# A change to a kernel

A Trainium2 kernel in Tile. Each change is traced through the code before it is run; then its result is given, and at the end why.

## The inputs

The reference program's inputs, by name, type and shape:

~~~text
x: float32 [2, 1024, 256]
cond_2048: float32 [2, 512]
cond_1024: float32 [2, 256]
mask_BxS_ik0: int32 [2, 1024]
mask_BxS_ff1: float32 [2, 1024]
L0_cond_ln_g: float32 [256]
L0_cond_ln_b: float32 [256]
L0_cond_ada_w: float32 [768, 512]
L0_cond_ada_b: float32 [768]
L0_cond_in_proj_w: float32 [1024, 256]
L0_cond_conv_w: float32 [512, 4]
L0_cond_conv_b: float32 [512]
L0_cond_x_proj_w: float32 [96, 512]
L0_cond_dt_proj_w: float32 [512, 64]
L0_cond_dt_proj_b: float32 [512]
L0_cond_A_log: float32 [512, 16]
L0_cond_D_param: float32 [512]
L0_cond_out_proj_w: float32 [256, 512]
L1_cond_norm1_g: float32 [256]
L1_cond_norm1_b: float32 [256]
L1_cond_norm2_g: float32 [256]
L1_cond_norm2_b: float32 [256]
L1_cond_Wx: float32 [512, 256]
L1_cond_bx: float32 [512]
L1_cond_Wz: float32 [512, 256]
L1_cond_bz: float32 [512]
L1_cond_Wf: float32 [256, 512]
L1_cond_bf: float32 [256]
L1_cond_Wada: float32 [768, 512]
L1_cond_bada: float32 [768]
L1_cond_Wc1: float32 [512, 512]
L1_cond_bc1: float32 [512]
L1_cond_Wc2: float32 [512, 512]
L1_cond_bc2: float32 [512]
L1_cond_Wdbc1: float32 [96, 512]
L1_cond_Wdt1: float32 [512, 64]
L1_cond_bdt1: float32 [512]
L1_cond_Alog1: float32 [512, 16]
L1_cond_Dp1: float32 [512]
L1_cond_Wdbc2: float32 [96, 512]
L1_cond_Wdt2: float32 [512, 64]
L1_cond_bdt2: float32 [512]
L1_cond_Alog2: float32 [512, 16]
L1_cond_Dp2: float32 [512]
L2_cond_norm_scale: float32 [256]
L2_cond_norm_bias: float32 [256]
L2_cond_Wq: float32 [256, 256]
L2_cond_bq: float32 [256]
L2_cond_Wk: float32 [256, 256]
L2_cond_bk: float32 [256]
L2_cond_Wv: float32 [256, 256]
L2_cond_bv: float32 [256]
L2_cond_film_emb_W: float32 [512, 512]
L2_cond_film_emb_b: float32 [512]
L2_cond_film_norm_scale: float32 [256]
L2_cond_film_norm_bias: float32 [256]
L2_cond_film_out_W: float32 [256, 256]
L2_cond_film_out_b: float32 [256]
L3_cond_norm_w: float32 [256]
L3_cond_norm_b: float32 [256]
L3_cond_q_w: float32 [256, 256]
L3_cond_q_b: float32 [256]
L3_cond_k_w: float32 [256, 256]
L3_cond_k_b: float32 [256]
L3_cond_v_w: float32 [256, 256]
L3_cond_v_b: float32 [256]
L3_cond_emb_w: float32 [512, 512]
L3_cond_emb_b: float32 [512]
L3_cond_sb_norm_w: float32 [256]
L3_cond_sb_norm_b: float32 [256]
L3_cond_out_w: float32 [256, 256]
L3_cond_out_b: float32 [256]
~~~

## The kernel

This version passes the check below. Parts that the changes do not touch are left out, as marked.

~~~python
from contextlib import ExitStack
import concourse.bass as bass
import concourse.tile as tile
from concourse import mybir
from concourse._compat import with_exitstack
from concourse.bass import ts
from concourse.bass_utils import run_bass_kernel_spmd
from concourse.masks import make_identity
F32 = mybir.dt.float32
I32 = mybir.dt.int32
AF = mybir.ActivationFunctionType
ALU = mybir.AluOpType
AX = mybir.AxisListType
B, T, D, DI, N, R = 2, 1024, 256, 512, 16, 64
H, DH = 16, 16
P = 128
NT = T // P
NS, DS = 4, 32
NK = N // NS
EPS = 1e-5
NEG = -1e30
RATES = (1750, 1750, 1000, 1100, 1250, 1250)
RATES3 = (640, 400)
_COLS = {}
_NCOLS = 0
for _name, _n in (
    ("ln_g0", 2), ("ln_b0", 2), ("ada_b0", 4), ("conv_w", 16), ("conv_b", 4),
    ("dt_b0", 4), ("D0", 4), ("Alog0", 64),
    ("n2g", 2), ("n2b", 2), ("bx", 4), ("bz", 4), ("bc1", 4), ("bc2", 4),
    ("dt_b1", 4), ("dt_b2", 4), ("D1", 4), ("D2", 4), ("Alog1", 64), ("Alog2", 64),
    ("ng2", 2), ("nb2", 2), ("bk2", 2), ("bv2", 2), ("emb_b2", 4), ("fg2", 2), ("fb2", 2),
    ("ng3", 2), ("nb3", 2), ("bq3", 4), ("bk3", 4), ("emb_b3", 4), ("fg3", 2), ("fb3", 2),
    ("mask3", 16),
):
    _COLS[_name] = (_NCOLS, _n)
    _NCOLS += _n
_ROWS = {n: i for i, n in enumerate(("bf1", "bq2", "bo2", "bv3", "bo3"))}
@with_exitstack
def kernel_body(ctx: ExitStack, tc: tile.TileContext, a: dict, out: bass.AP):
    nc = tc.nc
    const = ctx.enter_context(tc.tile_pool(name="const", bufs=1))
    wp = ctx.enter_context(tc.tile_pool(name="wp", bufs=1))
    act = ctx.enter_context(tc.tile_pool(name="act", bufs=15))
    hbp = ctx.enter_context(tc.tile_pool(name="hbp", bufs=8))
    small = ctx.enter_context(tc.tile_pool(name="small", bufs=2))
    dram = ctx.enter_context(tc.tile_pool(name="dram", bufs=1, space=bass.MemoryType.DRAM))
    home = [act]
    def abuf(shape=(P, T), dtype=F32, pool=None):
        return (pool or home[0]).tile(list(shape), dtype, tag="act", name="act_t")
    psum = []
    def wide():
        return psum[-1].tile([P, T], F32, tag="dA", name="dA_t", bufs=2)
    def bank(tag=None):
        tag = tag or mode["bank"]
        return psum[-1].tile([P, 512], F32, tag=tag, name=f"{tag}_t", bufs=banks[tag])
    banks = {"bank": 2, "ys": 2, "av": 1, "sc": 6}
    mode = {"bank": "bank", "part": False, "tail": False, "least": 640}
    def hb():
        return hbp.tile([P, T], F32, tag="hb", name="hb_t")
    def dbuf(shape, name):
        return dram.tile(list(shape), F32, tag=name, name=name)
    work, held = [0], [0]
    def mm(o, w, x, **kw):
        work[0] += x.shape[-1]
        nc.tensor.matmul(o, w, x, **kw)
    def flip(o, x):
        work[0] += P // 2
        nc.tensor.transpose(o, x, ident)
    delayed = []
    def later(slots, what):
        if mode["tail"]:
            what()
        else:
            delayed.append([slots, what])
    def flush(slots=None):
        for v in list(delayed):
            v[0] -= 1
            if slots is None or v[0] <= 0:
                delayed.remove(v)
                v[1]()
    def save(slots, to, t):
        later(slots, lambda: nc.sync.dma_start(to, t))
    cols = const.tile([P, _NCOLS], F32, tag="cols", name="cols")
    nc.sync.dma_start(cols, a["cols"])
    cT = const.tile([P, 4, B], F32, tag="cT", name="cT")
    nc.sync.dma_start(cT, a["condT"])
    mcol_i = const.tile([P, B * NT], I32, tag="mcol_i", name="mcol_i")
    nc.sync.dma_start(mcol_i, a["mask_i_cols"])
    ident = const.tile([P, P], F32, tag="ident", name="ident")
    make_identity(nc, ident)
    ones = const.tile([1, P], F32, tag="ones", name="ones")
    nc.gpsimd.memset(ones, 1.0)
    eps = const.tile([P, 1], F32, tag="eps", name="eps")
    nc.gpsimd.memset(eps, EPS)
    one = const.tile([P, 1], F32, tag="one", name="one")
    nc.gpsimd.memset(one, 1.0)
    blk = const.tile([P, P], F32, tag="blk", name="blk")
# ... lines 98 to 107 left out
    fold = const.tile([P, DS], F32, tag="fold", name="fold")
    nc.vector.tensor_reduce(fold, ident.rearrange("p (c n) -> p c n", n=NS), AX.X, ALU.add)
    keep = const.tile([P, B * NT], F32, tag="keep", name="keep")
    nc.vector.tensor_scalar(keep, mcol_i, 1.0, None, ALU.not_equal)
    def col(name, i=0, n=1):
        at, size = _COLS[name]
        assert i + n <= size
        return cols[:, at + i : at + i + n]
    def row(name):
        t = small.tile([P, D], F32, tag="row", name="row", bufs=1)
        nc.sync.dma_start(t, a["rows"][0, ts(_ROWS[name], D)].partition_broadcast(P))
        return t
    negA = []
    for i in range(3):
        t = const.tile([P, 64], F32, tag=f"negA{i}", name=f"negA{i}")
        nc.scalar.activation(t, col(f"Alog{i}", 0, 64), AF.Exp)
        nc.vector.tensor_scalar_mul(t, t, -1.0)
        negA.append(t)
    sc = const.tile([P, 4, B], F32, tag="sc", name="sc")
    nc.scalar.activation(sc, cT, AF.Silu)
    nc.scalar.preload_act_table_set("natural_log_exp_and_others")
    def small_t(shape, tag, bufs=2):
        return small.tile(list(shape), F32, tag=tag, name=tag, bufs=bufs)
    def load_k(name, width):
        tiles = []
        for k in range(4):
            t = abuf((P, width))
            nc.sync.dma_start(t, a[name][ts(k, P), :width])
            tiles.append(t)
        return tiles
    def cond_cols(w, bias, n, aff):
        o = const.tile([P, n, B], F32, tag=f"cc_{bias}", name=f"cc_{bias}")
        held[0] += 1
        ps = bank()
        for c in range(n):
            for k in range(4):
                mm(
                    ps[:, c * B : (c + 1) * B], w[k][:, ts(c, P)], sc[:, k, :],
                    start=(k == 0), stop=(k == 3),
                )
# ... lines 148 to 154 left out
    def cond_rows(w, scb, brow, at, b, name, res):
        def make():
            ps = bank()
            for k in range(4):
                mm(ps[:, :D], scb[:, k, b, :], w[k][:, at : at + D], start=(k == 0), stop=False)
            mm(ps[:, :D], ones, brow[:, at : at + D], start=False, stop=True)
            return ps
        def use(ps):
            o = const.tile([P, D], F32, tag=name, name=name)
            nc.scalar.copy(o, ps[:, :D])
            res.append(o)
        return make, use
    def affine(mod, scale_at, shift_at, g, bias, name):
        s = const.tile([P, 2, B], F32, tag=f"{name}s", name=f"{name}s")
        o = const.tile([P, 2, B], F32, tag=f"{name}o", name=f"{name}o")
        for c in range(2):
            nc.vector.tensor_scalar(
                s[:, c, :], mod[:, scale_at + c, :], 1.0, None, ALU.add
            )
            nc.vector.scalar_tensor_tensor(
                o[:, c, :], s[:, c, :], col(bias, c), mod[:, shift_at + c, :], ALU.mult, ALU.add
            )
            nc.vector.tensor_scalar(s[:, c, :], s[:, c, :], col(g, c), None, ALU.mult)
        return s, o
    def spread_cond():
        scb = abuf((P, 4, B, P))
        nc.scalar.copy(scb, sc.unsqueeze(3).to_broadcast([P, 4, B, P]))
        return scb
    cond = {"gate1": [], "s1": [], "o1": []}
    def cond_first():
        w = load_k("ada_w0", 2 * D)
        for _ in cond_cols(w, "ada_b0", 4, (2, 0, "ln_g0", "ln_b0", "aff0")):
            pass
        def gates():
            scb = spread_cond()
            brow, w = abuf((1, D)), abuf((P, 4, D))
            nc.sync.dma_start(brow, a["ada_row0"][:, 2 * D :])
            nc.sync.dma_start(
                w, a["ada_w0"][:, 2 * D :].rearrange("(k p) m -> p k m", p=P)
            )
# ... lines 195 to 203 left out
    def cond_later():
        scb = spread_cond()
        brow = abuf((1, 3 * D))
        nc.sync.dma_start(brow, a["ada_row1"])
        w = load_k("ada_w1", 3 * D)
        g1 = abuf((P, 2, D))
        nc.sync.dma_start(g1[:, 0, :], a["norm1_g"].partition_broadcast(P))
        nc.sync.dma_start(g1[:, 1, :], a["norm1_b"].partition_broadcast(P))
        yield 5 * T
        made = []
# ... lines 214 to 220 left out
        for b in range(B):
# ... lines 222 to 226 left out
            nc.gpsimd.tensor_tensor(s, s, g1[:, 0, :], ALU.mult)
            cond["s1"].append(s)
            cond["o1"].append(o)
            yield
    def cond_last():
        for i in (2, 3):
            w = load_k(f"emb_w{i}", 2 * D)
            yield 4 * T
            yield from cond_cols(
                w, f"emb_b{i}", 4, (0, 2, f"fg{i}", f"fb{i}", f"aff{i}")
            )
            yield
    def weight(name, k, width, at=0, k0=0, slots=0, tag=None):
        t = wp.tile(
            [P, k, width], F32, tag=tag or f"w{k * width}", name=f"w_{name}",
            bufs=4 if tag is None and k * width == 1024 else 1,
        )
        src = a[name].rearrange("(k p) m -> p k m", p=P)[:, k0 : k0 + k, at : at + width]
        if slots:
            save(slots, t, src)
        else:
            nc.sync.dma_start(t, src)
        return t
    def weight64(name, slots=0):
        t = wp.tile([R, DI], F32, tag="dt", name=f"w_{name}")
        if slots:
            save(slots, t, a[name])
        else:
            nc.sync.dma_start(t, a[name])
        return t
    def positions(src, i):
        return src[ts(i, 512), :].rearrange("(t p) d -> p t d", p=P)
    def pipe(*pairs):
        waiting = []
        for make, use in pairs:
            if len(waiting) == banks["bank"]:
                last = waiting.pop(0)
                last[0](last[1])
                held[0] -= 1
                if mode["part"]:
                    yield
            waiting.append((use, make()))
            held[0] += 1
            yield
        for use, ps in waiting:
            use(ps)
            held[0] -= 1
            yield
    def stats(src, mv):
        for j in range(4):
            st = small_t((P, 6), "st", 4)
            nc.vector.bn_stats(st, src[:, j, :])
            nc.vector.bn_aggr(mv[:, j, :], st)
    def root(mv):
        r = small_t((P, mv.shape[1]), "rstd", 4)
        nc.scalar.activation(r, mv[:, :, 1], AF.Ln, bias=eps)
        nc.scalar.activation(r, r, AF.Exp, scale=-0.5)
        return r
    def refine(mv, r):
        q = small_t((P, mv.shape[1]), "newt", 4)
        nc.vector.scalar_tensor_tensor(q, mv[:, :, 1], EPS, r, ALU.add, ALU.mult)
        nc.vector.tensor_tensor(q, q, r, ALU.mult)
        nc.vector.tensor_scalar(q, q, -0.5, 1.5, ALU.mult, ALU.add)
        nc.vector.tensor_tensor(r, r, q, ALU.mult)
        nc.vector.scalar_tensor_tensor(q, mv[:, :, 0], -1.0, r, ALU.mult, ALU.mult)
        return q
    def scaled(src, r, q):
        o = abuf((P, 4, D))
        for j in range(4):
            nc.scalar.activation(
                o[:, j, :], src[:, j, :], AF.Identity,
                bias=q[:, j : j + 1], scale=r[:, j : j + 1],
            )
        return o
    def normed(src, res):
        mv = small_t((P, 4 * len(src), 2), "mv", 4)
        for i, t in enumerate(src):
            stats(t, mv[:, ts(i, 4), :])
            yield
        r = root(mv)
        yield mode["least"] * 3 // 2
        q = refine(mv, r)
        yield
        for i, t in enumerate(src):
            res.append(scaled(t, r[:, ts(i, 4)], q[:, ts(i, 4)]))
            yield
    def silu(t):
        nc.scalar.activation(t, t, AF.Silu)
        nc.scalar.preload_act_table_set("natural_log_exp_and_others")
    def channels(src, dst, func, scale, bias, halves=(0, 1)):
        def turn(i, c):
            ps = bank()
            for j in range(4):
                flip(ps[:, ts(j, P)], src[halves.index(i)][:, j, ts(c, P)])
            return ps
        def take(i, c, ps):
            nc.scalar.activation(
                dst[c][:, ts(i, 512)], ps, AF.Identity, bias=bias(c), scale=scale(c)
            )
# ... lines 326 to 334 left out
    def project(w, src, m, ch, ps=None):
        ps = bank() if ps is None else ps
        n = len(src)
        for k in range(n):
            mm(
                ps, w[k // 2][:, k % 2, ts(m, P)], src[k][:, ts(ch, 512)],
                start=(k == 0), stop=(k == n - 1),
            )
        return ps
    def projected(w, src, func, bias, res, keep=True, to=None, count=None):
        def take(m, ch, ps):
            if ch == 0:
                res.append(abuf())
            kw = {} if bias is None else {"bias": bias(m)}
            nc.scalar.activation(res[-1][:, ts(ch, 512)], ps, AF.Identity, **kw)
        def leave(m):
            if func is AF.Silu:
                silu(res[-1])
            if to is not None:
                save(2, to[ts(m, P), :], res[-1])
            if not keep:
                res.pop()
            if count is not None:
                later(2, lambda: count.append(m))
        def ended(m, ch, ps):
            take(m, ch, ps)
            held[0] -= 1
            if ch == 1:
                if func is AF.Silu:
                    yield
                leave(m)
                yield
        waiting = []
        for m in range(4):
            for ch in range(2):
                if len(waiting) == banks["bank"]:
                    yield from ended(*waiting.pop(0))
                waiting.append((m, ch, project(w, src, m, ch)))
                held[0] += 1
                yield
        for v in waiting:
            yield from ended(*v)
    def by_position(w, src, t2, bias=None):
        ps = bank().rearrange("p (t d) -> p t d", t=2)
        n = len(src)
        for i in range(2):
            for k in range(n):
                mm(
                    ps[:, i, :], src[k][:, ts(2 * t2 + i, P)], w[:, k, :],
                    start=(k == 0), stop=(bias is None and k == n - 1),
                )
            if bias is not None:
                mm(ps[:, i, :], ones, bias[0:1, :], start=False, stop=True)
        return ps
    def twice(v, n=2):
        return v.unsqueeze(1).to_broadcast([P, n, D])
    def diag(v, name=None, out=None):
        t = small_t((P, P), name) if out is None else out
        nc.scalar.activation(t, ident, AF.Identity, scale=v)
        return t
    def ssm_inputs(key, u, w_xp, w_dt, dt_b, st):
        dbl = abuf((R + 2 * N, T))
        def low(ch):
            ps = bank()
            for k in range(4):
                mm(
                    ps[: R + 2 * N, :], w_xp[:, k, :], u[k][:, ts(ch, 512)],
                    start=(k == 0), stop=(k == 3),
                )
            return ps
        def take(ch, ps):
            nc.scalar.copy(dbl[:, ts(ch, 512)], ps[: R + 2 * N, :])
# ... lines 407 to 423 left out
        def high(d, ch):
            held[0] += 1
            ps = bank()
            mm(ps, w_dt[:, ts(d, P)], dbl[:R, ts(ch, 512)], start=True, stop=True)
            return ps
        def parts(d, ch, ps, dt, dtu):
            held[0] -= 1
            nc.scalar.activation(dt[:, ts(ch, 512)], ps, AF.Abs, bias=col(dt_b, d))
            if key == "00" and d == 0:
                nc.vector.tensor_scalar(
                    dtu[:, ts(ch, 512)], ps, col(dt_b, d), 0.0, ALU.add, ALU.max
                )
            else:
                nc.scalar.activation(dtu[:, ts(ch, 512)], ps, AF.Relu, bias=col(dt_b, d))
        def both(d, o, x, y, op):
            if key == "00" and d == 0:
                nc.vector.tensor_tensor(o[:, :512], x[:, :512], y[:, :512], op)
                nc.gpsimd.tensor_tensor(o[:, 512:], x[:, 512:], y[:, 512:], op)
            else:
                nc.gpsimd.tensor_tensor(o, x, y, op)
# ... lines 444 to 466 left out
    def layer0(b, st):
# ... lines 468 to 486 left out
        def smooth(m):
            nc.scalar.activation(u[m], u[m], AF.Silu)
            save(2, st["u"][ts(m, P), :], u[m])
# ... lines 490 to 508 left out
        for m in range(4 if b else 0):
# ... lines 510 to 512 left out
            def conv(ch):
                ps = bank()
                for j in range(4):
                    lag = j if ch == 0 else 0
                    mm(
                        ps[:, lag:], dg[3 - j], xin[:, 512 * ch + lag - j : 512 * ch + 512 - j],
                        start=(j == 0), stop=(j == 3),
                    )
                return ps
            def shifted(ch, ps):
                nc.scalar.activation(t[:, ts(ch, 512)], ps, AF.Identity, bias=col("conv_b", m))
# ... lines 524 to 530 left out
            save(2, st["u"][ts(m, P), :], t)
            u.append(t)
        yield from ssm_inputs(f"0{b}", u, w_xp, w_dt, "dt_b0", st)
        yield from projected(
            w_in[1:], xn, AF.Silu, None, [], False, st["g"], st["gates"]
        )
    def layer1(b, st1, st2):
        mz = []
        xn = []
        def way(i):
            return [weight(f"c{i}_w", 2, DI, 0, k) for k in (0, 2)]
        def one_way(i, st, wz):
            w_xp, w_dt = weight(f"xp_w{i}", 4, R + 2 * N, slots=2), weight64(f"dt_w{i}", 2)
            st["u"] = dbuf((DI, T), f"u{i}{b}")
            z = []
            yield from projected(
                wz, mz, AF.Identity, lambda m: col(f"bc{i}", m), z, True, st["u"]
            )
            yield from ssm_inputs(f"{i}{b}", z, w_xp, w_dt, f"dt_b{i}", st)
        def first():
            xt = yield from halves_of(x_of[1][b])
            w_z, w_x = [[weight("xz_w", 2, DI, at)] for at in (DI, 0)]
            st1["x"] = dbuf((T, D), f"x1{b}")
            skip = []
            yield from normed(xt, skip)
            for v in skip:
                nc.vector.tensor_tensor(v, v, twice(cond["s1"][b], 4), ALU.mult)
                nc.gpsimd.tensor_tensor(v, v, twice(cond["o1"][b], 4), ALU.add)
                yield
            o = []
            yield from normed(skip, o)
            for i, v in enumerate(skip):
                nc.gpsimd.tensor_tensor(v, v, twice(cond["gate1"][b], 4), ALU.mult)
                nc.gpsimd.tensor_tensor(xt[i], xt[i], v, ALU.add)
                save(3, positions(st1["x"], i), xt[i])
                yield
            xn.extend(abuf() for _ in range(2))
            yield from channels(
                o, xn, AF.Identity, lambda c: col("n2g", c), lambda c: col("n2b", c)
            )
            yield from projected(
                w_z, xn, AF.Identity, lambda m: col("bz", m), mz
            )
            wz1 = way(1)
            st2["g"] = dbuf((DI, T), f"g1{b}")
            yield from projected(
                w_x, xn, AF.Silu, lambda m: col("bx", m), [], False, st2["g"], st2["gates"]
            )
            wz2.append(way(2))
            yield from one_way(1, st1, wz1)
        def second():
            yield from one_way(2, st2, wz2[0])
        wz2 = []
        return first(), second()
    def load_src(src, bias, halves=(0, 1)):
        far = bias is not None and mode["tail"]
        xt = [abuf((P, 4, D)) for _ in halves]
        for i, t in zip(halves, xt):
            nc.sync.dma_start(t, positions(src, i))
            if far:
                nc.gpsimd.tensor_tensor(t, t, twice(bias, 4), ALU.add)
        return xt, None if far else bias
    def residual(y, w, xt, bias, dst, t2s=range(NT // 2)):
        def use(t2, ps):
            xr = xt[(t2 - t2s[0]) // 2][:, ts(t2 % 2, 2), :]
            nc.vector.tensor_tensor(xr, xr, ps, ALU.add)
            if dst is not None:
                save(2, dst[ts(t2, 2 * P), :].rearrange("(t p) d -> p t d", p=P), xr)
        return pipe(*(
            (lambda t2=t2: by_position(w, y, t2, bias), lambda ps, t2=t2: use(t2, ps))
            for t2 in t2s
        ))
    x_of = {n: [[] for _ in range(B)] for n in (1, 2, 3)}
    class Behind:
        def __init__(self):
            self.queue = []
            self.soon = []
            self.credit = 0
        def add(self, *steps):
            self.queue.extend(steps)
        def first(self, steps, slots):
            self.soon.append([slots, steps])
        def step(self):
            while self.queue or self.soon:
                if self.soon and self.soon[0][0] <= 0 and (held[0] == 0 or not self.queue):
                    self.queue.insert(0, self.soon.pop(0)[1])
                if not self.queue:
                    return 0
                at = work[0]
                try:
                    least = next(self.queue[0])
                    return max(work[0] - at, least or mode["least"])
                except StopIteration:
                    self.queue.pop(0)
            return 0
        def slot(self, columns):
            flush(1)
            for v in self.soon:
                v[0] -= 1
            self.credit = min(self.credit + columns, 2 * T)
            while (self.queue or self.soon) and self.credit > 0:
                cost = self.step()
                if not cost:
                    break
                self.credit -= cost
        def until(self, done):
            while not done():
                if delayed:
                    flush()
                    continue
                for v in self.soon:
                    v[0] = 0
                assert self.queue or self.soon
                self.step()
    behind = Behind()
    class Scan:
        def __init__(self, key, nA, Dp, rev, gate, add=None):
            self.st = {"key": key, "have": [], "gates": []}
            self.nA, self.Dp, self.rev, self.gate, self.add = nA, Dp, rev, gate, add
            self.bc = [[None] * NK, [None] * NK]
            self.sp, self.ys, self.rest = {}, {}, {}
        def load_bc(self, k):
            for w in range(2):
                t = bcp.tile([P, T], F32, tag="bc", name="bc")
                at = w * N + k * NS
                nc.sync.dma_start(
                    t,
                    self.st["bc"][at : at + NS, :].unsqueeze(0).to_broadcast([DS, NS, T]),
                )
                self.bc[w][k] = t
        def load_spread(self, c, w):
            behind.until(lambda: len(self.st["have"]) > c // 4)
            t = spread.tile([P, T], F32, tag=f"sp{w}", name=f"sp{w}")
            nc.sync.dma_start(
                t,
                self.st["dt"][w, c * DS : (c + 1) * DS, :]
                .unsqueeze(1).to_broadcast([DS, NS, T]),
            )
            self.sp[c, w] = t
        def load_rest(self, d):
            srcs = {"u": self.st["u"]}
            if self.add is not None:
                srcs["y"] = self.add.st["y"]
            self.rest[d] = {"D": diag(col(self.Dp, d), "dgD")}
            for key, src in srcs.items():
                t = fin.tile([P, T], F32, tag=f"f{key}", name=f"f{key}")
                nc.sync.dma_start(t, src[ts(d, P), :])
                self.rest[d][key] = t
        def halves(self, dram_t, d, cp):
            return [dram_t[d * P + 64 * cp : d * P + 64 * cp + 64, ts(ch, 512)] for ch in range(2)]
        def load_gate(self, d, cp):
            if self.gate:
                behind.until(lambda: len(self.st["gates"]) > d)
                t = fin.tile([P, 512], F32, tag="fg", name="fg")
                for ch, src in enumerate(self.halves(self.st["g"], d, cp)):
                    nc.sync.dma_start(t[ts(ch, 64), :], src)
                self.rest[d]["g"] = t
        def decay(self, c, k):
            dA = wide()
            at = c * NK + k
            nc.scalar.activation(dA, self.sp[c, 0], AF.Exp, scale=self.nA[:, at : at + 1])
            return dA
        def inputs(self, c, k):
            e = hb()
            nc.gpsimd.tensor_tensor(e, self.sp[c, 1], self.bc[0][k], ALU.mult)
            return e
        def tile(self, c, k, dA, e):
            far = k % 2 == 1 and c % 2 == 0
            h = e if far else dA
            if self.rev:
                nc.vector.tensor_tensor_scan(
                    h[:, ::-1], dA[:, ::-1], e[:, ::-1], 0.0, ALU.mult, ALU.add
                )
            else:
                nc.vector.tensor_tensor_scan(h, dA, e, 0.0, ALU.mult, ALU.add)
            if far:
                return lambda: nc.gpsimd.tensor_tensor(e, h, self.bc[1][k], ALU.mult)
            nc.vector.tensor_tensor(e, h, self.bc[1][k], ALU.mult)
        def begin(self, d, cp):
            self.ys[d, cp] = bank("ys")
            rest = self.rest[d]
            r = ts(cp, 64)
            for ch in range(2):
                o = self.ys[d, cp][ts(ch, 64), :]
                nc.tensor.matmul(
                    o, rest["D"][r, r], rest["u"][r, ts(ch, 512)], start=True, stop=False
                )
                if self.add is not None:
                    nc.tensor.matmul(
                        o, ident[r, r], rest["y"][r, ts(ch, 512)], start=False, stop=False
                    )
        def fold(self, d, cp, k, es):
            for ch in range(2):
                for j, e in enumerate(es):
                    at = 64 * ch + DS * j
                    nc.tensor.matmul(
                        self.ys[d, cp][at : at + DS, :], fold, e[:, ts(ch, 512)],
                        start=False, stop=(k == NK - 1),
                    )
        def finish(self, d, cp):
            t = yp.tile([P, 512], F32, tag="y", name="y")
            if self.gate:
                nc.vector.tensor_tensor(t, self.ys[d, cp], self.rest[d]["g"], ALU.mult)
            else:
                nc.scalar.copy(t, self.ys[d, cp])
            if "y" not in self.st:
                self.st["y"] = dbuf((DI, T), f"y_{self.st['key']}")
            for ch, dst in enumerate(self.halves(self.st["y"], d, cp)):
                save(1, dst, t[ts(ch, 64), :])
    def chain(scans, rates, early, mid, after):
        pairs = [
            (i, d, cp, k)
            for i in range(len(scans)) for d in range(4) for cp in range(2) for k in range(NK)
        ]
        made = {"decay": {}, "inputs": {}}
        def ahead(n, kind):
            if n < 2 * len(pairs):
                i, d, cp, k = pairs[n // 2]
                made[kind][n] = getattr(scans[i], kind)(4 * d + 2 * cp + n % 2, k)
        def fold(p):
            i, d, cp, k = pairs[p]
            if k == 0:
                scans[i].begin(d, cp)
            scans[i].fold(d, cp, k, [made["inputs"].pop(2 * p + j) for j in range(2)])
        def following(p):
            q = p - pairs[p][3] + NK
            if q < len(pairs):
                i, d, cp, _ = pairs[q]
                return scans[i], 4 * d + 2 * cp
# ... lines 760 to 773 left out
        for p, (i, d, cp, k) in enumerate(pairs):
# ... lines 775 to 794 left out
            ended = pairs[p - 3][:3] if p > 2 and k == 2 else None
            if ended and not scans[ended[0]].gate:
                scans[ended[0]].finish(*ended[1:])
            rest = s.tile(4 * d + 2 * cp, k, made["decay"].pop(2 * p), made["inputs"][2 * p])
# ... lines 799 to 805 left out
            ahead(2 * p + 2, "decay")
            if k == 2 and nxt:
                nxt[0].load_spread(nxt[1] + 1, 0)
            ahead(2 * p + 4, "inputs")
            if rest:
                rest()
            if k == 1 and nxt:
                nxt[0].load_spread(nxt[1] + 1, 1)
            behind.slot(rates[i])
            s.tile(4 * d + 2 * cp + 1, k, made["decay"].pop(2 * p + 1), made["inputs"][2 * p + 1])
            if final and i + 1 < len(scans):
                scans[i + 1].load_bc(k)
        fold(len(pairs) - 1)
        scans[-1].finish(3, 1)
        flush()
    def stylize(b, y, aff, w_o, bias, src, dst, halves=(0, 1), to=None):
# ... lines 822 to 832 left out
        )
        if to is not None:
            to.extend(xt)
    def halves_of(there):
        while not there:
            yield 2 * T
        return list(there)
    def normed_channels(there, g, bias, xn, then=lambda: None):
        xb = yield from halves_of(there)
        o = []
        yield from normed(xb, o)
        then()
        xn.extend(abuf() for _ in range(2))
        yield from channels(o, xn, AF.Identity, lambda c: col(g, c), lambda c: col(bias, c))
    def layer2(b, src, dst):
        w_qk, w_vo = [weight("w2", 2, 2 * D, 2 * i * D) for i in range(2)]
        w_k = [w_qk[:, :, D:]]
        mneg_i, mneg = abuf((P, T), I32), abuf()
        nc.sync.dma_start(mneg_i, a["mask_i"][b].partition_broadcast(P))
        xn = []
        yield from normed_channels(x_of[2][b], "ng2", "nb2", xn)
        nc.vector.tensor_scalar(mneg, mneg_i, 1.0, NEG, ALU.is_equal, ALU.mult)
        kp = [abuf((P, 4, D)) for _ in range(2)]
        for c in range(2):
            kT = abuf()
            def masked(ch, ps):
                nc.vector.scalar_tensor_tensor(
                    kT[:, ts(ch, 512)], ps, col("bk2", c), mneg[:, ts(ch, 512)],
                    ALU.add, ALU.add,
                )
# ... lines 863 to 866 left out
            mx = small_t((P, 1), "kmx")
            nc.vector.tensor_reduce(mx, kT, AX.X, ALU.max, negate=True)
            yield
            sm = small_t((P, 1), "ksm")
# ... lines 871 to 877 left out
            def turned(i):
                ps = bank()
                for j in range(4):
                    flip(ps[:, ts(j, P)], kT[:, ts(4 * i + j, P)])
                return ps
            def put(i, ps):
                nc.scalar.copy(kp[i][:, :, ts(c, P)], ps.rearrange("p (t d) -> p t d", t=4))
# ... lines 885 to 888 left out
        def kept(t2, ps):
            for i in range(2):
                t = 2 * t2 + i
                nc.vector.tensor_scalar(
                    vp[t // 4][:, t % 4, :], ps[:, i, :],
                    keep[:, b * NT + t : b * NT + t + 1], None, ALU.mult,
                )
        yield from pipe(*(
            (lambda t2=t2: by_position(w_vo[:, :, 0:D], xn, t2),
             lambda ps, t2=t2: kept(t2, ps))
            for t2 in range(NT // 2)
        ))
        r_bq2 = row("bq2")
        qT = [abuf() for _ in range(2)]
        rq = small.tile([P, NT, H], F32, tag="rq", name="rq", bufs=1)
        for t2 in range(NT // 2):
            ps = by_position(w_qk[:, :, 0:D], xn, t2)
            held[0] += 1
            yield
            pv = ps.rearrange("p t (h e) -> p (t h) e", e=DH)
            mx = small_t((P, 2 * H), "qmx")
            nc.vector.tensor_tensor(ps, ps, twice(r_bq2), ALU.add)
            nc.vector.tensor_reduce(mx, pv, AX.X, ALU.max)
            q = small_t((P, 2, D), "t2", 1)
            qv = q.rearrange("p t (h e) -> p (t h) e", e=DH)
            nc.vector.tensor_tensor(
                qv, pv, mx.unsqueeze(2).to_broadcast([P, 2 * H, DH]), ALU.subtract
            )
            held[0] -= 1
            yield
            nc.scalar.activation(q, q, AF.Exp)
            yield mode["least"] * 3 // 2
            ps = bank()
            for c in range(2):
                for i in range(2):
                    flip(ps[:, ts(2 * c + i, P)], q[:, i, ts(c, P)])
            rv = rq[:, ts(t2, 2), :].rearrange("p t h -> p (t h)")
            held[0] += 1
            nc.vector.tensor_reduce(rv, qv, AX.X, ALU.add)
            nc.vector.reciprocal(rv, rv)
            yield
            for c in range(2):
                nc.scalar.copy(qT[c][:, ts(t2, 256)], ps[:, ts(c, 256)])
            held[0] -= 1
            yield
        at = small.tile([P, 2, P], F32, tag="at", name="at", bufs=1)
        def inner(c):
            ps = bank()
            for t in range(NT):
                mm(
                    ps[:, :P], vp[t // 4][:, t % 4, ts(c, P)], kp[t // 4][:, t % 4, ts(c, P)],
                    start=(t == 0), stop=(t == NT - 1),
                )
            return ps
        yield from pipe(*(
            (lambda c=c: inner(c),
# ... lines 945 to 950 left out
        def outer(t2):
            ps = bank()
            for i in range(2):
                for c in range(2):
                    mm(
                        ps[:, ts(2 * i + c, P)], qT[c][:, ts(2 * t2 + i, P)], at[:, c, :],
                        start=True, stop=True,
                    )
            return ps
        def divided(t2, ps):
            nc.vector.tensor_tensor(
                y[t2 // 2][:, ts(t2 % 2, 2), :].rearrange("p t (h e) -> p (t h) e", e=DH),
                ps.rearrange("p (h e) -> p h e", e=DH),
                rq[:, ts(t2, 2), :].rearrange("p t h -> p (t h)").unsqueeze(2)
                .to_broadcast([P, 2 * H, DH]),
                ALU.mult,
            )
# ... lines 968 to 972 left out
    def layer3(b, st):
# ... lines 974 to 978 left out
        def zeros():
            for _ in range(NT // 2):
                v = abuf((P, 2, H, 32))
                nc.gpsimd.memset(v, 0.0)
                nc.gpsimd.memset(v[:, :, :, DH : DH + 1], 1.0)
                vs.append(v)
        yield from normed_channels(x_of[3][b], "ng3", "nb3", xn, zeros)
        mrow = abuf((4, T))
        nc.sync.dma_start(mrow, a["mask_f"][b].partition_broadcast(4))
        def masked(t2, ps):
            nc.vector.tensor_tensor(ps, ps, twice(r_bv3), ALU.add)
            for i in range(2):
                nc.scalar.activation(
                    vs[t2][:, i, :, 0:DH], ps[:, i, :].rearrange("p (h e) -> p h e", e=DH),
                    AF.Identity, scale=col("mask3", b * NT + 2 * t2 + i),
                )
            st["v"].append(vs[t2])
        yield from pipe(*(
            (lambda t2=t2: by_position(w_v, xn, t2),
             lambda ps, t2=t2: masked(t2, ps))
            for t2 in range(NT // 2)
        ))
        nc.vector.tensor_scalar(mrow, mrow, 1.0, 1e6, ALU.subtract, ALU.mult)
        for g in range(4):
            qa, ka = [abuf(pool=act if b else None) for _ in range(2)]
            def put(o, ch, bias, ps):
                nc.scalar.activation(o[:, ts(ch, 512)], ps, AF.Identity, bias=bias)
            yield from pipe(
                *((lambda ch=ch: project(w_q, xn, g, ch),
                   lambda ps, ch=ch: put(qa, ch, col("bq3", g), ps)) for ch in range(2)),
                *((lambda ch=ch: project(w_k, xn, g, ch),
                   lambda ps, ch=ch: put(ka, ch, col("bk3", g), ps)) for ch in range(2)),
            )
            save(2, ka[DH + 1 :: 32, :], mrow)
            later(2, lambda v=(qa, ka): st["qk"].append(v))
            yield
    def last(b, st, src, i):
        w_o = weight("vo_w3", 2, D, D)
        y = [abuf((P, 4, D))]
        def turn(t):
            ps = bank()
            for g in range(4):
                flip(ps[:, ts(g, P)], st["y"][g][:, ts(t, P)])
            return ps
        def divide(t, ps):
            pv = ps.rearrange("p (h e) -> p h e", e=32)
            rs = small_t((P, H, 1), "rs")
            nc.vector.reciprocal(rs, pv[:, :, DH : DH + 1])
            nc.vector.tensor_tensor(
                y[0][:, t % 4, :].rearrange("p (h e) -> p h e", e=DH),
                pv[:, :, 0:DH], rs.to_broadcast([P, H, DH]), ALU.mult,
            )
        yield from pipe(*(
            (lambda t=t: turn(t), lambda ps, t=t: divide(t, ps))
            for t in range(4 * i, 4 * i + 4)
        ))
        yield from stylize(b, y, "aff3", w_o, row("bo3"), src, out[b], (i,))
    def attention(sts, done):
        groups = [(b, g) for b in range(B) for g in range(4)]
        mx, mh = {}, {}
        def qk(n):
            b, g = groups[n]
            behind.until(lambda: len(sts[b]["qk"]) > g)
            return sts[b]["qk"][g]
        def score(n, step, j, top):
            qa, ka = qk(n)
            r = slice(32 * j, 32 * j + 32)
            at, wide_at = divmod(step, 2) if top else divmod(step, NT)[::-1]
            w, x = (qa, ka) if top else (ka, qa)
            ps = bank("sc")
            nc.tensor.matmul(
                ps, w[r, ts(at, P)], x[r, ts(wide_at, 512)], start=True, stop=True
            )
            return ps
        def top(n, step, j, ps):
            t, ch = divmod(step, 2)
            if n not in mh:
                mh[n] = small.tile([P, NT, 2, 4], F32, tag="mh", name="mh", bufs=2)
            nc.vector.tensor_reduce(mh[n][:, t, ch, j : j + 1], ps, AX.X, ALU.max)
        def maxima(n, half):
            h = slice(4 * half, 4 * half + 4)
            nc.vector.tensor_tensor(
                tops.rearrange("p t (j i) -> p t j i", i=32)[:, :, :, DH],
                mh[n][:, h, 0, :], mh[n][:, h, 1, :], ALU.max,
            )
            yield
            ps = bank("sc")
            for t in range(4):
                flip(ps[:, ts(t, P)], tops[:, t, :])
            yield
            qa = qk(n)[0]
            nc.vector.tensor_tensor(
                qa[:, ts(half, 512)], qa[:, ts(half, 512)], ps, ALU.subtract
# ... lines 1072 to 1074 left out
        nc.gpsimd.memset(tops, 0.0)
        def sums(part, n, step, es):
            b, g = groups[n]
            ch, t = divmod(step, NT)
            if t == 0 and part == 0:
                sums.av = bank("av")
            for j in range(4):
                at = (j % 2) * 512 + part * 256
                nc.tensor.matmul(
                    sums.av[32 * j : 32 * j + 32, ts(part, 256)],
                    sts[b]["v"][t // 2][:, t % 2, 4 * g + j, :], es[j // 2][:, at : at + 256],
                    start=(t == 0 and part == 0), stop=(t == NT - 1 and part == 1),
                )
            if t == NT - 1 and part == 1:
                if ch == 0:
                    sts[b]["y"].append(abuf())
                nc.vector.tensor_copy(sts[b]["y"][-1][:, ts(ch, 512)], sums.av)
        late = None
        half1 = None
        for n in range(-1, len(groups)):
            has_e, has_m = n >= 0, n + 1 < len(groups)
            rate = RATES3[max(n, 0) // 4]
            half0 = None
            for step in range(2 * NT):
                if half1 is not None:
                    next(half1)
                if step == 9 and has_m:
                    half0 = maxima(n + 1, 0)
                if half0 is not None and step < 12:
                    next(half0)
                es = [hb() for _ in range(2)] if has_e else None
                for part in range(2):
                    e = [2 * part, 2 * part + 1]
                    m = [2 - 2 * part, 3 - 2 * part]
                    if not has_m:
                        e, m = (range(4), []) if part == 0 else ([], [])
                    if not has_e:
                        e, m = ([], range(4)) if part == 0 else ([], [])
                    made = []
                    for i in range(4):
                        for js, kind in ((e, False), (m, True)):
                            if i < len(js):
                                ps = score(n + 1 if kind else n, step, js[i], kind)
                                made.append((kind, js[i], ps))
                    for kind, j, ps in made:
                        if kind:
                            top(n + 1, step, j, ps)
                        else:
                            nc.scalar.activation(
                                es[j // 2][:, ts(j % 2, 512)], ps, AF.Exp
                            )
                    if late is not None:
                        sums(part, *late)
                        if part == 1 and late[0] % 4 == 3 and late[1] == NT - 1:
                            done(late[0] // 4, 0)
                        if part == 1:
                            late = None
                    behind.slot(rate)
                if has_e:
                    late = (n, step, es)
                if step == 2:
                    half1 = None
            if has_m:
                half1 = maxima(n + 1, 1)
            if n in (3, 7):
                for part in range(2):
                    sums(part, *late)
                late = None
                done(n // 4, 1)
        mode.update(bank="sc", part=False)
        while behind.queue or behind.soon:
            behind.slot(2 * T)
    x2 = [dbuf((T, D), f"x2{b}") for b in range(B)]
    x3 = [dbuf((T, D), f"x3{b}") for b in range(B)]
    ctx.enter_context(tc.manual_schedule())
    sts = [{"v": [], "qk": [], "y": []} for _ in range(B)]
    with ExitStack() as s:
        bcp, spread, fin, yp = [
            s.enter_context(tc.tile_pool(name=n, bufs=k))
            for n, k in (("bcp", 8), ("spread", 3), ("fin", 1), ("yp", 2))
        ]
        psum.append(s.enter_context(tc.tile_pool(name="psS", bufs=1, space=bass.MemoryType.PSUM)))
        s00 = Scan("00", negA[0], "D0", False, True)
        s01 = Scan("01", negA[0], "D0", False, True)
        s10 = Scan("10", negA[1], "D1", False, False)
        s20 = Scan("20", negA[2], "D2", True, True, s10)
        s11 = Scan("11", negA[1], "D1", False, False)
        s21 = Scan("21", negA[2], "D2", True, True, s11)
        p00, p01 = layer0(0, s00.st), layer0(1, s01.st)
        p10, p20 = layer1(0, s10.st, s20.st)
        p11, p21 = layer1(1, s11.st, s21.st)
        class Closing:
            def __init__(self, name, gate, b, st, src, dst, n, bias=None):
                self.name, self.gate, self.b, self.st = name, gate, b, st
                self.src, self.dst, self.n, self.bias = src, dst, n, bias
            def early(self):
                gate = cond[self.gate][self.b]
                self.w = weight(self.name, 4, D, tag="wout")
                self.row = self.bias and row(self.bias)
                nc.gpsimd.tensor_tensor(self.w, self.w, twice(gate, 4), ALU.mult)
                if self.bias:
                    nc.gpsimd.tensor_tensor(self.row, self.row, gate, ALU.mult)
            def mid(self):
                self.y = [abuf() for _ in range(4)]
                for d in range(3):
                    nc.sync.dma_start(self.y[d], self.st["y"][ts(d, P), :])
                self.res = load_src(self.src(), self.row)
            def after(self):
                there = []
                def load():
                    nc.sync.dma_start(self.y[3], self.st["y"][3 * P :, :])
                    there.append(1)
                def steps():
                    while not there:
                        yield 2 * T
                    yield from residual(self.y, self.w, *self.res, self.dst)
                    x_of[self.n][self.b].extend(self.res[0])
                later(3, load)
                behind.first(steps(), 5)
        outs = [
            Closing("out_w0", "gate0", b, s0.st, lambda b=b: a["x"][b], None, 1)
            for b, s0 in enumerate((s00, s01))
        ] + [
            Closing("f_w", "gate1", b, s2.st, lambda s1=s1: s1.st["x"], x2[b], 2, "bf1")
            for b, (s1, s2) in enumerate(((s10, s20), (s11, s21)))
        ]
        behind.add(p00)
        for _ in range(7):
            behind.step()
        behind.add(
            cond_first(), cond_later(), p01, p10, p20, cond_last(), p11, p21,
            layer2(0, x2[0], x3[0]), layer3(0, sts[0]),
        )
        chain(
            [s00, s01, s10, s20, s11, s21],
            RATES,
            *zip(*[*(
                (o.early, o.mid, o.after) if o else (lambda: None,) * 3
                for o in (outs[0], outs[1], None, outs[2], None)
            ), (outs[3].early, lambda: None, lambda: None)]),
        )
        behind.until(lambda: len(sts[0]["qk"]) == 4)
    home[0] = ctx.enter_context(tc.tile_pool(name="act2", bufs=17))
    psum.append(ctx.enter_context(tc.tile_pool(name="psA", bufs=1, space=bass.MemoryType.PSUM)))
    banks["bank"] = 1
    mode.update(part=True, tail=True, least=320)
    outs[3].mid()
    outs[3].after()
    def done(b, half):
        behind.add(last(b, sts[b], x3[b], half))
    behind.add(layer2(1, x2[1], x3[1]), layer3(1, sts[1]))
    attention(sts, done)
def _layout(i):
    import numpy as np
    f = {k: np.asarray(v) for k, v in i.items()}
    def cols(v):
        return v.reshape(-1, P).T
    def cols2(v):
        return v.reshape(-1, P, v.shape[1]).transpose(1, 0, 2).reshape(P, -1)
    def states(v):
        o = v.reshape(DI // DS, DS, NK, NS).transpose(1, 3, 0, 2)
        return o.reshape(P, -1)
    def heads(v, const_at=None):
        o = np.zeros((*v.shape[:-1], H, 32), v.dtype)
        o[..., :DH] = v.reshape(*v.shape[:-1], H, DH)
        if const_at is not None:
            o[..., const_at] = 1.0
        return o.reshape(*v.shape[:-1], H * 32)
# ... lines 1243 to 1293 left out
def kernel(**inputs):
    import concourse.bacc as bacc
    nc = bacc.Bacc("TRN2", target_bir_lowering=False, num_devices=1)
    arrays = _layout(inputs)
    aps = {
        k: nc.dram_tensor(f"in_{k}", v.shape, mybir.dt.from_np(v.dtype), kind="ExternalInput").ap()
        for k, v in arrays.items()
    }
    out = nc.dram_tensor("out", (B, T, D), F32, kind="ExternalOutput").ap()
# ... lines 1303 to 1307 left out
~~~

## The check

Each version is built for the chip and then run in the instruction-level simulator with its race detector on. The run must end, and the outputs must be finite and agree with the reference within bounds. A version can fail by a data race, a semaphore race, a deadlock, NaN or inf, wrong values, a read of memory that it has not written, or a refusal by the build. The simulator fills memory that was never written with NaN and refuses most reads of bytes that still belong to an earlier tile. Tile gives a tile its slot at its first write; tiles of one tag take their slots in the order in which the code first writes them, while other ready work may be reordered; a deadlock over slots is found when the kernel is built. The race detector takes semaphore waits and drains, with what follows from them, as order. Queue order serves between TensorE's matmuls and transposes, except in the row-tile case below; on another engine it does not order a compute instruction's write after an earlier compute instruction's read, whatever the distance. It also counts as data races, when nothing orders them, two engines on one PSUM bank and 32-partition quadrant, reads included; two matmuls from different row tiles of one tiling mode into one bank and quadrant; and two Pool instructions in which different Q7 cores both read or both write the same 16 partitions, the cores being counted from each operand's start partition. A wait on an engine's compute instruction covers its earlier compute instructions. Most reads of SBUF or PSUM bytes last written under another tensor's name are refused, padding included.

## Change 1, to the kernel above

~~~diff
--- before.py
+++ after.py
@@ -20,7 +20,6 @@
 EPS = 1e-5
 NEG = -1e30
 RATES = (1750, 1750, 1000, 1100, 1250, 1250)
-RATES3 = (640, 400)
 _COLS = {}
 _NCOLS = 0
 for _name, _n in (
@@ -54,7 +53,7 @@
         tag = tag or mode["bank"]
         return psum[-1].tile([P, 512], F32, tag=tag, name=f"{tag}_t", bufs=banks[tag])
     banks = {"bank": 2, "ys": 2, "av": 1, "sc": 6}
-    mode = {"bank": "bank", "part": False, "tail": False, "least": 640}
+    mode = {"bank": "bank", "tail": False, "least": 640}
     def hb():
         return hbp.tile([P, T], F32, tag="hb", name="hb_t")
     def dbuf(shape, name):
@@ -257,14 +256,17 @@
     def positions(src, i):
         return src[ts(i, 512), :].rearrange("(t p) d -> p t d", p=P)
     def pipe(*pairs):
+        if mode["tail"]:
+            for make, use in pairs:
+                use(make())
+                yield
+            return
         waiting = []
         for make, use in pairs:
             if len(waiting) == banks["bank"]:
                 last = waiting.pop(0)
                 last[0](last[1])
                 held[0] -= 1
-                if mode["part"]:
-                    yield
             waiting.append((use, make()))
             held[0] += 1
             yield
@@ -627,6 +629,10 @@
             flush(1)
             for v in self.soon:
                 v[0] -= 1
+            if mode["tail"]:
+                for _ in range(columns):
+                    self.step()
+                return
             self.credit = min(self.credit + columns, 2 * T)
             while (self.queue or self.soon) and self.credit > 0:
                 cost = self.step()
@@ -904,7 +910,8 @@
         for t2 in range(NT // 2):
             ps = by_position(w_qk[:, :, 0:D], xn, t2)
             held[0] += 1
-            yield
+            if not mode["tail"]:
+                yield
             pv = ps.rearrange("p t (h e) -> p (t h) e", e=DH)
             mx = small_t((P, 2 * H), "qmx")
             nc.vector.tensor_tensor(ps, ps, twice(r_bq2), ALU.add)
@@ -926,7 +933,8 @@
             held[0] += 1
             nc.vector.tensor_reduce(rv, qv, AX.X, ALU.add)
             nc.vector.reciprocal(rv, rv)
-            yield
+            if not mode["tail"]:
+                yield
             for c in range(2):
                 nc.scalar.copy(qT[c][:, ts(t2, 256)], ps[:, ts(c, 256)])
             held[0] -= 1
@@ -1093,7 +1101,6 @@
         half1 = None
         for n in range(-1, len(groups)):
             has_e, has_m = n >= 0, n + 1 < len(groups)
-            rate = RATES3[max(n, 0) // 4]
             half0 = None
             for step in range(2 * NT):
                 if half1 is not None:
@@ -1129,7 +1136,7 @@
                             done(late[0] // 4, 0)
                         if part == 1:
                             late = None
-                    behind.slot(rate)
+                    behind.slot(1)
                 if has_e:
                     late = (n, step, es)
                 if step == 2:
@@ -1141,9 +1148,9 @@
                     sums(part, *late)
                 late = None
                 done(n // 4, 1)
-        mode.update(bank="sc", part=False)
+        mode["bank"] = "sc"
         while behind.queue or behind.soon:
-            behind.slot(2 * T)
+            behind.slot(1)
     x2 = [dbuf((T, D), f"x2{b}") for b in range(B)]
     x3 = [dbuf((T, D), f"x3{b}") for b in range(B)]
     ctx.enter_context(tc.manual_schedule())
@@ -1167,6 +1174,7 @@
             def __init__(self, name, gate, b, st, src, dst, n, bias=None):
                 self.name, self.gate, self.b, self.st = name, gate, b, st
                 self.src, self.dst, self.n, self.bias = src, dst, n, bias
+                self.last = n == 2 and b == 1
             def early(self):
                 gate = cond[self.gate][self.b]
                 self.w = weight(self.name, 4, D, tag="wout")
@@ -1175,14 +1183,24 @@
                 if self.bias:
                     nc.gpsimd.tensor_tensor(self.row, self.row, gate, ALU.mult)
             def mid(self):
-                self.y = [abuf() for _ in range(4)]
-                for d in range(3):
+                if self.last:
+                    behind.until(lambda: len(sts[0]["qk"]) == 4)
+                self.y = [abuf() for _ in range(2 if self.last else 3)]
+                for d in range(len(self.y)):
                     nc.sync.dma_start(self.y[d], self.st["y"][ts(d, P), :])
+                if not self.last:
+                    self.rest()
+            def rest(self):
+                for d in range(len(self.y), 4):
+                    self.y.append(abuf())
+                    if self.last:
+                        nc.sync.dma_start(self.y[d], self.st["y"][ts(d, P), :])
                 self.res = load_src(self.src(), self.row)
             def after(self):
                 there = []
                 def load():
-                    nc.sync.dma_start(self.y[3], self.st["y"][3 * P :, :])
+                    if not self.last:
+                        nc.sync.dma_start(self.y[3], self.st["y"][3 * P :, :])
                     there.append(1)
                 def steps():
                     while not there:
@@ -1190,7 +1208,7 @@
                     yield from residual(self.y, self.w, *self.res, self.dst)
                     x_of[self.n][self.b].extend(self.res[0])
                 later(3, load)
-                behind.first(steps(), 5)
+                behind.first(steps(), 7 if self.last else 5)
         outs = [
             Closing("out_w0", "gate0", b, s0.st, lambda b=b: a["x"][b], None, 1)
             for b, s0 in enumerate((s00, s01))
@@ -1211,14 +1229,14 @@
             *zip(*[*(
                 (o.early, o.mid, o.after) if o else (lambda: None,) * 3
                 for o in (outs[0], outs[1], None, outs[2], None)
-            ), (outs[3].early, lambda: None, lambda: None)]),
+            ), (outs[3].early, outs[3].mid, lambda: None)]),
         )
         behind.until(lambda: len(sts[0]["qk"]) == 4)
     home[0] = ctx.enter_context(tc.tile_pool(name="act2", bufs=17))
     psum.append(ctx.enter_context(tc.tile_pool(name="psA", bufs=1, space=bass.MemoryType.PSUM)))
     banks["bank"] = 1
-    mode.update(part=True, tail=True, least=320)
-    outs[3].mid()
+    mode["tail"] = True
+    outs[3].rest()
     outs[3].after()
     def done(b, half):
         behind.add(last(b, sts[b], x3[b], half))
~~~

### Trace

1. Hunks in order.
- `RATES3` goes; `mode` loses `"part"`.
- `pipe`: with `mode["tail"]` each pair runs `use(make())`, one yield, no `held` count; the `part` yield goes.
- `Behind.slot`: in the tail, `columns` calls of `step()`, no credit.
- layer2's query loop: two yields skipped in the tail, around a `bank()` tile.
- attention: `behind.slot(1)` in place of `rate`; the closing loop also uses `slot(1)`.
- `Closing`: `last` marks `outs[3]`; `mid` drains layer3(0), then allocates two `y` tiles (tag `act`); new `rest` allocates the other two and loads the residual; `load` skips its DMA; soon-delay 7 for 5.
- chain's list gets `outs[3].mid`; after the chain `rest()` replaces `mid()`; `least` stays 640.

2. `last` selection. `n == 2 and b == 1` holds only for the fourth Closing. For the other three, `mid` makes three tiles, loads d = 0..2, then `rest` runs `range(3, 4)`, which appends one unwritten tile and calls `load_src`; `load` fills `self.y[3]` later. This is the former sequence: a slot is taken at first write, so y[3] is still taken in `load`. Unchanged.

3. `outs[3]` rows. `mid` reads `self.st["y"][0:256]`, d = 0 and 1. `rest` loads d = 2 and 3 after chain's `scans[-1].finish(3, 1)` and `flush()`, so those DRAM writes are recorded before the reads, and Tile adds the waits. Does `mid` come after the saves for d = 0, 1? The spot where chain calls `mid` is left out. Index 5 pairs with s21, like index 3 with s20, where `mid` already reads d = 0..2. Two rows are a subset of those three. Any `save` still delayed is flushed by the `until` loop or by the `slot` calls that follow each pair. `"y"` exists in `st` since the first finish.

4. The `until` inside `mid`. It is called from chain, not from inside a behind step, so no generator re-enters itself. Remaining work is at most the tail of the list up to `layer3(0, sts[0])`; its x input comes from `outs[2].after`, scan 3, in `soon` or run. `until` zeroes the soon delays, flushes `delayed`, and the qk appends made with `later(2, ...)` get flushed. The assertion `self.queue or self.soon` can fire only if qk is short with nothing queued or delayed; layer3(0) appends all four before ending. PSUM in the chain: two dA tiles of two banks, two `bank`, two `ys`, eight in all; the forced steps use `bank` only, as before.

5. Tag `row`, one buffer. `outs[3].early` writes `row("bf1")`, read last in `load_src`, now in `rest`. Could layer2(0) or layer3(0) need a row between? Those generators ran, before too, no later than the `until` that preceded `outs[3].mid()`, and `load_src` stood after that. The order early, then the drain, then `load_src` is kept, and pacing ahead of `mid` in the chain is unchanged, so the same row allocations lie before `early`. Nothing new waits on that slot.

6. Slots of `act` (15). After layer3(0): four `vs` of 2*16*32*4 = 4096 bytes and eight qa/ka, 12 slots. Two y tiles make 14, so the drain before them and the count 2 fit. y[2], y[3] and the two residual tiles go to `act2`, since `home[0]` was rebound. That is four in act2, against six before. `residual` reads the list of four tiles whatever their pool. After the residual the two act slots return.

7. `rest` followed by `after` in the tail: `later` runs `load` at once, `there` is filled, and the four y tiles have all been written. `mode["tail"]` is set before `rest`, so `far` is true, the bias is added by GpSimd in SBUF and `None` is returned, as before. No unwritten read.

8. Soon delay 7. Slots 1 to 6: layer2(1) starts and yields in `halves_of`; `held` is zero because every producer in the chain paired its counts. At slot 7 the entry reaches 0 and is inserted in front. Residual takes four yields, slots 7 to 10; then `x_of[2][1]` is filled and layer2(1) goes on. No starvation.

9. `pipe` with one `bank` buffer. Each `make` takes a bank and `use` reads it before the next `make`, so allocation and release alternate. In the query loop: `by_position`, vector add, max, subtract, then a yield; the exp; `bank()` for the flips, then the copies. The first tile has its last read (subtract) before the second `bank()`. The two omitted yields only remove switch points. PE against Vector or Scalar on this bank is a tile dependency, which Tile turns into waits. The PSUM page of the Trainium skill says same-bank, same-quadrant use by two engines is a collision; here each handover follows a tracked dependency. `held` returns to zero in both halves.

10. Pacing against slots of `act` for batch 1: `abuf(pool=act if b else None)` takes eight more. Free: 15 - 12 = 3 after the residual, plus 2 per finished batch-0 group. A group n loop has 16 * 2 = 32 slots: n = -1 is 1..32, n = 0 is 33..64, n = 1 is 65..96, n = 2 is 97..128. Now one step per slot; a layer3 group takes 4 + 1 = 5 steps. With about 85 steps ahead (stylize and channels partly left out, so uncertain), group 0 begins near slot 87, group 3 near 102. At n = 2, 3 + 4 = 7 slots are available, and the eighth tile is written near slot 104. Does that deadlock?

11. Following it: the eighth tile, ka of group (1,3), waits for reads of batch-0 group 2, whose scores run until slot 128. Those scores need qa, ka, tag `sc` and `hb`, none of which depends on the waiting put. The put's own PSUM tile is tag `bank`, used in the tail only by behind work. So the data graph has no cycle: group 2 ends, the slot frees, ka is written. Only strict code order on ScalarE, with later exps stuck behind that put, would close a cycle; the stated rule lets other ready work be reordered. What `manual_schedule` forbids is not visible, and the step count is not exact, so this is a residual risk.

12. Too slow instead? n = 3 needs `qk(4)`; by then 128 steps have run, and `behind.until` forces the rest. `done` adds `last` after layer3(1); y tiles of batch 0 sit in act2 alongside the four `vs`: 4 + 4 plus xn and working tiles stay below 17. The closing loop steps until the queue and soon are empty; `slot(1)` performs a step each trip, so it ends. The `later` calls run immediately in the tail.

13. Numerics: every instruction keeps its operands; only order and pool change. `last`'s two halves read `sts["y"]` after the sums have been issued, as before.

14. Weighing: no unordered access, missing write or changed operand appears. The riskiest new access is the early load of `y[0]`, `y[1]` in the chain, closed by `for d in range(len(self.y))` reading only rows of d = 0, 1. The slot pressure of step 10 is the remaining doubt, a possible build deadlock. The forecast is a pass.

Verdict before the run: it passes the check (chance of passing: 69 in 100).

### Result

The version deadlocked.

~~~text
DeadlockException: Deadlock detected!
Tile act_t_9006 (needed by I-9011, InstActivation from kernel.py::1013) is waiting for a slot of tag 'act' of pool 'act' (bufs=15); all of that tag's slots are held by act_t_6294, act_t_6297, act_t_6300, act_t_6303, act_t_6588, act_t_6589, act_t_6664, act_t_6665, act_t_6890, act_t_8683, act_t_8684, act_t_8788, act_t_8789, act_t_8900, act_t_8901.
Tile bank_t_9028 (needed by I-9029, InstMatmult from kernel.py::64) is waiting for a slot of tag 'bank' of pool 'psA' (bufs=1); all of that tag's slots are held by bank_t_9008.
If the tiles on a line above must be live at the same time, raise bufs= for their tag or give some of them another tag.
  line 1321, in kernel: with tile.TileContext(nc) as tc:
~~~

## Trying a fix

`act_t_9006`, the output of the line 1013 `put`, finds all 15 `act` slots held. By number they are likely four `vs` (6294 to 6303), `qa`/`ka` of batch-0 groups 2 and 3, single tile 6890 (likely the unprinted `tops`, missed in step 10), and three batch-1 pairs. So 9006 is group (1,3)'s `qa`. It needs group (0,2)'s slots, whose scores continue through loop n = 2. `behind.slot(1)` emits the put before that loop ends, and `manual_schedule` evidently keeps it ahead of the exps freeing those scores' PSUM, against step 11. `bank_t_9028` only waits behind that put, which reads `bank_t_9008`. A repair must hold batch-1 group g until batch-0 group g - 1's scores are emitted. A gate in `layer3` does this at any pace.

~~~diff
--- before.py
+++ after.py
@@ -54,5 +54,5 @@
         return psum[-1].tile([P, 512], F32, tag=tag, name=f"{tag}_t", bufs=banks[tag])
     banks = {"bank": 2, "ys": 2, "av": 1, "sc": 6}
-    mode = {"bank": "bank", "tail": False, "least": 640}
+    mode = {"bank": "bank", "tail": False, "least": 640, "over": 0}
     def hb():
         return hbp.tile([P, T], F32, tag="hb", name="hb_t")
@@ -1009,4 +1009,6 @@
         nc.vector.tensor_scalar(mrow, mrow, 1.0, 1e6, ALU.subtract, ALU.mult)
         for g in range(4):
+            while b and mode["over"] < g:
+                yield
             qa, ka = [abuf(pool=act if b else None) for _ in range(2)]
             def put(o, ch, bias, ps):
@@ -1143,4 +1145,5 @@
                     half1 = None
             if has_m:
+                mode["over"] = n + 1
                 half1 = maxima(n + 1, 1)
             if n in (3, 7):
~~~

Group g now starts only after loop g - 1, so its slots' last readers precede its puts. `until` cannot spin: batch-1 group g is first needed in loop g + 3, when `over` is at least g. The gate holds no `bank` tile. Group 3 moves into loop n = 3, keeping `xn` and `mrow` in `act2` slightly longer, with room by the printed counts. The unprinted `stylize` part, first reached after this deadlock, is the main remaining risk. Chance of passing: 77 in 100.

The patched version passed the check.

The run confirms that holding back batch-1 pairs removes the deadlock; which engine queue closed it stays untested, and nothing was run on a chip. The patch cures the fault and gives up overlapping group (1,3) with loop n = 2. "`bank_t_9028` only waits" is false: its matmul also stands on TensorE before group 2's remaining scores. Naming `tops` guesses at left-out lines. "A repair must hold" is too strict: the message also offers a larger `bufs` or another tag. That `stylize` is "first reached after this deadlock" does not fit the printed code: `to.extend(xt)` in `stylize` is the only printed line that can fill `x_of[3]`, which `layer3` awaits, so left-out lines of `layer2` very likely call it earlier.

## Why change 1 failed

The rule, from code and message: under `tc.manual_schedule()` a tile's release must not lie behind its waiter on any engine queue; here the put stands on ScalarE and the next matmul on TensorE. In the passing kernel a `project` step cost 1024 columns against a `rate` of 640 or 400, which kept the groups later. With the gate, at n = g the tag holds at most 4 + 1 + (8 - 2g) + (2g + 2) = 15.

On a chip. The build stops while the instructions are being ordered, so no program exists and nothing reaches a chip.

The trace in hindsight. Step 11 went wrong. Step 10 had reached the place and asked about a deadlock. Step 11 closed it with "So the data graph has no cycle" and "used in the tail only by behind work". It named strict order on ScalarE as the one way to close a cycle, then set it aside, and did not follow `banks["bank"] = 1`: the next `project` matmul needs that one bank, and it stands on TensorE before group 2's remaining scores. The printed `ctx.enter_context(tc.manual_schedule())` was set aside as unknown, though it was the warning that code order counts.

Step 9 looked only at the order of `make` and `use`, not at a `use` that waits for its own output slot.

Step 10's count is off by one: six slots were open to batch 1, so the seventh tile blocked, not the eighth. The unprinted holder was not needed to see the danger, since eight exceeds seven too.

To carry over. When a change alters how fast background work is interleaved, count the slots open at each allocation. Then check whether the reads that free a slot are issued behind the waiter on any engine queue, including through a one-slot PSUM tag that the waiter holds.
